# A change to a kernel

A Trainium2 kernel in raw Bass. Each change is traced through the code before it is run; then its result is given, and at the end why.

## The inputs

The reference program's inputs, by name, type and shape:

~~~text
x: float32 [16, 128, 256]
cond_2048: float32 [16, 256]
L0_cond_Wq: float32 [128, 128]
L0_cond_Wo: float32 [128, 128]
L1_cond_ada_w: float32 [256, 1536]
L1_cond_ada_b: float32 [1536]
L1_cond_qkv_w: float32 [256, 6144]
L1_cond_qkv_b: float32 [6144]
L1_cond_out_w: float32 [2048, 256]
L1_cond_out_b: float32 [256]
L1_cond_ffn_w1: float32 [256, 1024]
L1_cond_ffn_b1: float32 [1024]
L1_cond_ffn_w2: float32 [1024, 256]
L1_cond_ffn_b2: float32 [256]
~~~

## The kernel

This version passes the check below. Parts that the changes do not touch are left out, as marked.

~~~python
from contextlib import ExitStack
import concourse.bass as bass
from concourse import mybir
ALU = mybir.AluOpType
ACT = mybir.ActivationFunctionType
F32 = mybir.dt.float32
F32R = mybir.dt.float32r
I32 = mybir.dt.int32
AX_X = mybir.AxisListType.X
P = 128
B, T, DIM = 16, 128, 256
NH, DK = 8, 16
UNITS = B // 2 * 4
NEG = -1e30
H, DH = 16, 128
KT = DIM // P
INNER = H * DH
MLP = 4 * DIM
MC = MLP // P
GB = 4
NG = B // GB
GT = GB * T
ROWS_ONE = 48
EPS = 1e-6
QKV_COLS = KT * 3 * INNER
W_COLS = QKV_COLS + H * DIM
CHUNK = 1024
SC = DH ** -0.5
FFN_COLS = KT * MLP + MC * DIM
X2_COL = FFN_COLS
HID_COL = X2_COL + KT * B * T
C_AQ, C_AK, C_BH, C_RA, C_CA, C_CB, C_ID = 0, 1, 2, 3, 4, 5, 8
def wait(eng, sem, value):
    if not isinstance(value, int) or value > 0:
        eng.wait_ge(sem, value)
def build(nc, x, cond, Wq, Wo, ada_w, ada_b, qkv_w, qkv_b, out_w, out_b, ffn_w1, ffn_b1, ffn_w2, ffn_b2, consts, out):
    top = ExitStack()
    def sem(name):
        return top.enter_context(nc.semaphore(name))
    def sb(ctx, name, shape, dt=F32):
        return ctx.enter_context(nc.sbuf_tensor(name, shape, dt))
    with top:
        X = sb(top, "X", [P, B, DIM])
        w_hi = sb(top, "w_hi", [P, W_COLS], F32R)
        w_lo = sb(top, "w_lo", [P, W_COLS], F32R)
        cst = sb(top, "cst", [P, C_ID + P])
# ... lines 47 to 55 left out
        ident = cst[:, C_ID:C_ID + P]
        psum = [top.enter_context(nc.psum_tensor(f"bank{i}", [P, 512], F32)) for i in range(4)]
        ring = top.enter_context(nc.psum_tensor("ring", [P, 4, 512], F32))
# ... lines 59 to 61 left out
        kept = nc.dram_tensor("kept", (B, T, DIM), F32).ap()
# ... lines 63 to 73 left out
def first_block(nc, sem, sb, x, cond, Wq, Wo, ada_w, ada_b, qkv_w, qkv_b, out_w, out_b, ffn_b1, ffn_b2,
                consts, X, w_hi, w_lo, cst, ada, gb1, gb2, qkvb, qb_s, adab, ob, b1, b2, ident, psum, ring):
    vbank, tbank, O = psum[0], psum[1], [psum[2], psum[3]]
    with ExitStack() as ctx:
        wqo = sb(ctx, "wqo", [P, 2, P])
        wqoT = sb(ctx, "wqoT", [P, 2, P])
        wst = sb(ctx, "wst", [P, 4, P])
        cnd = sb(ctx, "cnd", [B, DIM])
        cndT = sb(ctx, "cndT", [P, KT, B])
        mb = sb(ctx, "mb", [P, 512])
        R = sb(ctx, "R", [P, 512])
        C = sb(ctx, "C", [P, 512])
        xs = sb(ctx, "xs", [P, 512])
        hs = sb(ctx, "hs", [P, 512], F32R)
        qst = sb(ctx, "qst", [P, 4, 512], F32R)
        kst = sb(ctx, "kst", [P, 4, 512], F32R)
        qst2 = sb(ctx, "qst2", [P, 512], F32R)
        mcol = sb(ctx, "mcol", [P, 4, P])
        pt = sb(ctx, "pt", [P, 2, 1024])
        V = sb(ctx, "V", [P, 4, NH, DK + 1])
        rin = sb(ctx, "rin", [P, 2, 2 * NH])
        ctxs = sb(ctx, "ctxs", [P, 4, P])
        ctxT = sb(ctx, "ctxT", [P, 512])
        stage = sb(ctx, "stage", [P, 2, CHUNK])
        l_small, l_w, l_x0, l_x, l_ada, l_mb, l_xs = (sem(n) for n in (
            "l_small", "l_w", "l_x0", "l_x", "l_ada", "l_mb", "l_xs"))
        l_st = [sem("l_st0"), sem("l_st1")]
        pe_wT, wT_done, pe_ada, ada_done, set_done, wst_done, pool_set = (sem(n) for n in (
            "pe_wT", "wT_done", "pe_ada", "ada_done", "set_done", "wst_done", "pool_set"))
        pe_proj, act_h, dve_st, pool_st, pe_s, dve_max, pe_t, dve_q2, pe_st, act_exp, pe_pv = (sem(n) for n in (
            "pe_proj", "act_h", "dve_st", "pool_st", "pe_s", "dve_max", "pe_t", "dve_q2", "pe_st", "act_exp", "pe_pv"))
        pe_v, act_v, dve_rin, dve_ctx, pe_ctxT, act_ctxT, pe_out, dve_x, dve_rc, act_hi, pool_lo = (sem(n) for n in (
            "pe_v", "act_v", "dve_rin", "dve_ctx", "pe_ctxT", "act_ctxT", "pe_out", "dve_x", "dve_rc", "act_hi",
            "pool_lo"))
        qkv_v = qkv_w.rearrange("(k p) n -> p k n", p=P)
        outw_v = out_w.rearrange("(h p) n -> p h n", p=P)
        NGR = UNITS // 4
        def run(eng, step):
            for n in range(-4, 4):
                step(n // 4, n % 4)
            with eng.Fori(1, NGR - 1) as g:
                for t in range(4):
                    step(g, t)
            for n in range(UNITS - 4, UNITS + 2):
                step(n // 4, n % 4)
        def unit(g, t, ahead):
            u = g * 4 + t + ahead
            if isinstance(u, int) and not 0 <= u < UNITS:
                return None, None
            return u, (t + ahead) % 4
        def pair(g):
            return not isinstance(g, int) or 0 <= g < NGR
        with nc.Block() as block:
            @block.sync
            def _(sp):
                sp.dma_start(cst[:, :], consts).then_inc(l_small, 16)
                sp.dma_start(wqo[:, 0, :], Wq).then_inc(l_w, 16)
                sp.dma_start(wqo[:, 1, :], Wo).then_inc(l_w, 16)
                sp.dma_start(cnd[:, :], cond).then_inc(l_w, 16)
                sp.dma_start(X[:, 0:2, :], x[0:2].rearrange("b p d -> p b d")).then_inc(l_x0, 16)
                def mask(g):
                    wait(sp, dve_rc, g)
                    src = cond[2 * g:2 * g + 2, :].rearrange("b d -> (b d)").partition_broadcast(P)
                    sp.dma_start(mb[:, :], src).then_inc(l_mb, 16)
                def statics(g):
                    wait(sp, pe_v, g)
                    sp.dma_start(xs[:, :].rearrange("p (b d) -> p b d", b=2),
                                 x[2 * g:2 * g + 2].rearrange("b p d -> p b d")).then_inc(l_xs, 16)
                mask(0)
                statics(0)
                sp.dma_start(pt[:, :, :].rearrange("p a n -> p (a n)")[:, 0:6 * DIM], ada_w[0:P, :]).then_inc(l_ada, 16)
                sp.dma_start(stage[:, :, :].rearrange("p a n -> p (a n)")[:, 0:6 * DIM],
                             ada_w[P:2 * P, :]).then_inc(l_ada, 16)
                sp.dma_start(X[:, 2:B, :], x[2:B].rearrange("b p d -> p b d")).then_inc(l_x, 16)
                for dst, src, n in ((adab, ada_b, 12), (ob, out_b, KT), (b1, ffn_b1, MC), (b2, ffn_b2, KT)):
                    sp.dma_start(dst[:, :], src.rearrange("(n p) -> p n", p=P),
                                 allow_slow_non_contiguous=True).then_inc(l_small, 16)
                sp.dma_start(qkvb[:, :, :], qkv_b.rearrange("(s h p) -> p s h", s=3, p=P),
                             allow_slow_non_contiguous=True).then_inc(l_small, 16)
                for c in range(W_COLS // CHUNK):
                    if c < 2:
                        sp.wait_ge(ada_done, 1)
                    else:
                        sp.wait_ge(pool_lo, 2 * (c - 1))
                    if c < QKV_COLS // CHUNK:
                        k, n = divmod(c, 3 * INNER // CHUNK)
                        src = qkv_v[:, k, n * CHUNK:(n + 1) * CHUNK]
                        dst = stage[:, c % 2, :]
                    else:
                        n = c - QKV_COLS // CHUNK
                        src = outw_v[:, n * 4:n * 4 + 4, :]
                        dst = stage[:, c % 2, :].rearrange("p (h n) -> p h n", h=4)
                    sp.dma_start(dst, src).then_inc(l_st[c % 2], 16)
                    if c % 2 == 1 and c // 2 + 1 < NGR:
                        mask(c // 2 + 1)
                        statics(c // 2 + 1)
            @block.gpsimd
            def _(pool):
                pool.memset(mcol[:, :, :], 0.0)
                pool.memset(wst[:, :, :], 0.0)
                pool.memset(V[:, :, :, :], 1.0).then_inc(pool_set, 1)
                def step(g, t):
                    u, j = unit(g, t, 3)
                    if u is not None:
                        if t == 1:
                            wait(pool, dve_rc, g + 2)
                        wait(pool, dve_st, u + 1)
                        pool.tensor_tensor(qst[:, j, :], qst[:, j, :].bitcast(F32), R[:, :], ALU.mult)
                        pool.tensor_tensor(kst[:, j, :], kst[:, j, :].bitcast(F32), C[:, :],
                                           ALU.mult).then_inc(pool_st, 1)
                    n, _ = unit(g, t, 0)
                    if n is not None:
                        wait(pool, act_hi, n + 1)
                        cols = bass.ds(n * 512, 512)
                        pool.tensor_tensor(w_lo[:, cols], stage[:, t // 2, t % 2 * 512:t % 2 * 512 + 512],
                                           w_hi[:, cols].bitcast(F32), ALU.subtract).then_inc(pool_lo, 1)
                run(pool, step)
            @block.tensor
            def _(pe):
                pe.wait_ge(l_small, 96)
                pe.wait_ge(l_w, 48)
                for i in range(2):
                    nc.tensor.transpose(tbank[:, i * P:(i + 1) * P], wqo[:, i, :], ident)
# ... lines 197 to 208 left out
                pe.wait_ge(ada_done, 1)
                pe.wait_ge(wst_done, 1)
                pe.wait_ge(pool_set, 1)
                pe.wait_ge(l_x0, 16)
                def values(g):
                    wait(pe, l_xs, 16 * (g + 1))
                    for bk in range(4):
                        last = nc.tensor.matmul(tbank[:, bk * P:(bk + 1) * P], xs[:, bk * P:(bk + 1) * P],
                                                wqoT[:, 0, :], start=True, stop=True)
                    last.then_inc(pe_v, 1)
                def pv(n, j, b):
                    for s in range(2):
                        for qt in range(2):
                            col = qt * 8 * (DK + 1) + (2 * j + s) * (DK + 1)
                            for kt in range(2):
                                p0 = (s * 2 + kt) * 256 + qt * P
                                last = nc.tensor.matmul(O[b][:, col:col + DK + 1], pt[:, b, p0:p0 + P],
                                                        V[:, b * 2 + kt, 2 * j + s, :], start=(kt == 0),
                                                        stop=(kt == 1))
                    last.then_inc(pe_pv, 1)
                def scores(u, ju, b):
                    wait(pe, dve_max, 2 * u + b)
                    for qt in range(2):
                        for s in range(2):
                            r = slice(64 * s, 64 * s + 64)
                            q0 = b * 256 + qt * P
                            last = nc.tensor.matmul(ring[:, s, qt * 256:qt * 256 + 256], qst[r, ju, q0:q0 + P],
                                                    kst[r, ju, b * 256:b * 256 + 256], start=True, stop=True)
                    last.then_inc(pe_s, 1)
                def shifted(u, ju, b):
                    wait(pe, act_exp, 2 * u + b)
                    for kt in range(2):
                        for s in range(2):
                            r = slice(64 * s, 64 * s + 64)
                            k0 = b * 256 + kt * P
                            last = nc.tensor.matmul(ring[:, 2 + s, kt * 256:kt * 256 + 256], kst[r, ju, k0:k0 + P],
                                                    qst2[r, b * 256:b * 256 + 256], start=True, stop=True)
                    last.then_inc(pe_st, 1)
                def step(g, t):
                    n, j = unit(g, t, 0)
                    u1, j1 = unit(g, t, 1)
                    u2, j2 = unit(g, t, 2)
                    u4, j4 = unit(g, t, 4)
                    if u1 is not None:
                        wait(pe, dve_max, 2 * u1 + 2)
                        if t == 0:
                            wait(pe, act_v, g + 1)
                        elif t == 1 and pair(g - 1):
                            wait(pe, act_ctxT, g)
                        elif t == 2 and pair(g - 1):
                            wait(pe, dve_x, g)
                        for i in range(4):
                            last = nc.tensor.transpose(tbank[:, i * P:(i + 1) * P], mcol[:, i, :], ident)
                        last.then_inc(pe_t, 1)
                    if u2 is not None:
                        wait(pe, pool_st, u2 + 1)
                        scores(u2, j2, 0)
                    if n is not None:
                        if t == 0:
                            wait(pe, act_v, g + 1)
                            wait(pe, dve_ctx, g)
                        wait(pe, act_exp, 2 * n + 1)
                        pv(n, j, 0)
                    if u1 is not None:
                        wait(pe, dve_q2, u1 + 1)
                        shifted(u1, j1, 0)
                    if t == 0 and pair(g - 1):
                        wait(pe, dve_ctx, g)
                        for i in range(4):
                            last = nc.tensor.transpose(tbank[:, i * P:(i + 1) * P], ctxs[:, i, :], ident)
                        last.then_inc(pe_ctxT, 1)
                    if t == 1 and pair(g - 1):
                        wait(pe, act_ctxT, g)
                        nc.tensor.matmul(tbank[:, :], wqoT[:, 1, :], ctxT[:, :], start=True,
                                         stop=True).then_inc(pe_out, 1)
                    if n is not None:
                        wait(pe, act_exp, 2 * n + 2)
                        pv(n, j, 1)
                    if t == 3 and pair(g + 1):
                        values(g + 1)
                    if u2 is not None:
                        scores(u2, j2, 1)
                    if u1 is not None:
                        shifted(u1, j1, 1)
                    if u4 is not None:
                        wait(pe, dve_st, u4)
                        if t == 0 and isinstance(g, int) and g == 0:
                            pe.wait_ge(l_x, 16)
                        nc.tensor.matmul(vbank[:, :].rearrange("p (b d) -> p b d", b=2), wst[:, j4, :],
                                         X[:, bass.ds(g * 2 + 2, 2), :], start=True, stop=True).then_inc(pe_proj, 1)
                run(pe, step)
            @block.scalar
            def _(act):
                def step(g, t):
                    if t == 0 and pair(g - 1):
                        wait(act, pe_ctxT, g)
                        nc.scalar.copy(ctxT[:, :], tbank[:, :]).then_inc(act_ctxT, 1)
                    u, _ = unit(g, t, 1)
                    def exponentials(b):
                        wait(act, pe_st, 2 * u + b + 1)
                        wait(act, pe_pv, 2 * (u - 1) + b + 1)
                        nc.scalar.activation(pt[:, b, :], ring[:, 2:4, :], ACT.Exp,
                                             scale=DK ** -0.5).then_inc(act_exp, 1)
                    if u is not None:
                        exponentials(0)
                    if t == 3 and pair(g + 1):
                        wait(act, pe_v, g + 2)
                        if isinstance(g, int) and g == -1:
                            act.wait_ge(pool_set, 1)
                        nc.scalar.copy(V[:, :, :, 0:DK],
                                       tbank[:, :].rearrange("p (k h d) -> p k h d", k=4, h=NH)).then_inc(act_v, 1)
                    if u is not None:
                        exponentials(1)
                    u4, _ = unit(g, t, 4)
                    if u4 is not None:
                        wait(act, pe_proj, u4 + 1)
                        nc.scalar.activation(hs[:, :], vbank[:, :], ACT.Identity,
                                             bias=cst[:, C_BH:C_BH + 1]).then_inc(act_h, 1)
                    n, _ = unit(g, t, 0)
                    if n is not None:
                        wait(act, l_st[t // 2], 16 * (g + 1))
                        nc.scalar.copy(w_hi[:, bass.ds(n * 512, 512)],
                                       stage[:, t // 2, t % 2 * 512:t % 2 * 512 + 512]).then_inc(act_hi, 1)
                run(act, step)
            @block.vector
            def _(dve):
                count = [0]
                def chain(ins):
                    count[0] += 1
                    ins.then_inc(set_done, 1)
                    dve.wait_ge(set_done, count[0])
                dve.wait_ge(pe_wT, 1)
                chain(dve.tensor_copy(wqoT[:, :, :], tbank[:, 0:256].rearrange("p (i n) -> p i n", i=2)))
                dve.tensor_copy(cndT[:, :, :], tbank[:, 256:256 + KT * B].rearrange("p (k n) -> p k n", k=KT)
                                ).then_inc(wT_done, 1)
                dve.wait_ge(pool_set, 1)
                wv = wst[:, :, :].rearrange("p j (s e d) -> p (j s) e d", s=2, d=DK)
                for slot in range(3):
                    last = dve.tensor_copy(wv[:, :, slot, :], wqoT[:, 0, :].rearrange("p (h d) -> p h d", h=NH))
                last.then_inc(wst_done, 1)
                dve.wait_ge(pe_ada, 1)
                chain(dve.tensor_tensor(ada[:, :, :], vbank[:, 0:12 * B].rearrange("p (m b) -> p m b", m=12),
                                        adab[:, :, None].to_broadcast([P, 12, B]), ALU.add))
                chain(dve.tensor_scalar(ada[:, 2:4, :], ada[:, 2:4, :], 1.0, None, ALU.add))
                chain(dve.tensor_scalar(ada[:, 8:10, :], ada[:, 8:10, :], 1.0, None, ALU.add))
                chain(dve.tensor_tensor(gb1[:, :, :], ada[:, 4:6, :], ob[:, :, None].to_broadcast([P, KT, B]), ALU.mult))
                chain(dve.tensor_tensor(gb2[:, :, :], ada[:, 10:12, :], b2[:, :, None].to_broadcast([P, KT, B]),
                                        ALU.mult))
                dve.tensor_scalar(qb_s[:, :], qkvb[:, 0, :], SC, None, ALU.mult).then_inc(ada_done, 1)
                def step(g, t):
                    if t == 0 and pair(g - 1):
                        wait(dve, pe_pv, 8 * g)
                        ov = [o[:, 0:16 * (DK + 1)].rearrange("p (h d) -> p h d", d=DK + 1) for o in O]
                        for b in range(2):
                            last = dve.reciprocal(rin[:, b, :], ov[b][:, :, DK])
                        last.then_inc(dve_rin, 1)
                        wait(dve, dve_rin, g)
                        for b in range(2):
                            last = dve.tensor_tensor(
                                ctxs[:, 2 * b:2 * b + 2, :].rearrange("p q (h d) -> p (q h) d", d=DK),
                                ov[b][:, :, 0:DK], rin[:, b, :, None].to_broadcast([P, 2 * NH, DK]), ALU.mult)
                        last.then_inc(dve_ctx, 1)
                    u, ju = unit(g, t, 1)
                    if u is not None:
                        wait(dve, pe_t, u + 1)
                        dve.tensor_tensor(qst2[:, :], tbank[:, :], qst[:, ju, :].bitcast(F32),
                                          ALU.add).then_inc(dve_q2, 1)
                    u2, _ = unit(g, t, 2)
                    def maxima(b):
                        wait(dve, pe_s, 2 * u2 + b + 1)
                        dst = mcol[:, 2 * b:2 * b + 2, :].rearrange("p q (s r) -> p s q r", s=2)[
                            :, :, :, ROWS_ONE + 1]
                        src = ring[:, 0:2, :].rearrange("p s (q k) -> p s q k", q=2)
                        dve.tensor_reduce(dst, src, AX_X, ALU.max, negate=True).then_inc(dve_max, 1)
                    if u2 is not None:
                        maxima(0)
                    if t == 1 and pair(g - 1):
                        wait(dve, pe_out, g)
                        xg = X[:, bass.ds(g * 2 - 2, 2), :]
                        dve.tensor_tensor(xg, tbank[:, :].rearrange("p (b d) -> p b d", b=2), xg,
                                          ALU.add).then_inc(dve_x, 1)
                    if t == 1 and pair(g + 1):
                        wait(dve, pool_st, 4 * g + 4)
                        wait(dve, l_mb, 16 * (g + 2))
                        dve.tensor_scalar(R[:, :], mb[:, :], cst[:, C_RA:C_RA + 1], None, ALU.mult)
                        dve.tensor_scalar(C[:, :], mb[:, :], cst[:, C_CA:C_CA + 1], cst[:, C_CB:C_CB + 1],
                                          ALU.mult, ALU.add).then_inc(dve_rc, 1)
                    u, ju = unit(g, t, 3)
                    if u is not None:
                        wait(dve, act_h, u + 1)
                        h = hs[:, :].bitcast(F32)
                        dve.scalar_tensor_tensor(qst[:, ju, :], h, cst[:, C_AQ:C_AQ + 1], vbank[:, :],
                                                 ALU.mult, ALU.add)
                        dve.scalar_tensor_tensor(kst[:, ju, :], h, cst[:, C_AK:C_AK + 1], vbank[:, :],
                                                 ALU.mult, ALU.add).then_inc(dve_st, 1)
                    if u2 is not None:
                        maxima(1)
                run(dve, step)
def layernorm(nc, sem, sb, tag, X, ada, scale0, shift0, ident, banks, xf, ffn_weights=None, save=None):
    with ExitStack() as ctx:
        xn = sb(ctx, f"xn_{tag}", [P, B, DIM])
# ... lines 410 to 416 left out
        with nc.Block() as block:
            if save:
                @block.sync
                def _(sp):
                    sp.dma_start(save[0].rearrange("b p d -> p b d"), X[:, :, :]).then_inc(save[1], 16)
            if ffn_weights:
                w1, w2, raw, w_hi, w_lo = ffn_weights
                @block.sync
                def _(sp):
                    sp.dma_start(raw[:, 0:KT * MLP].rearrange("p (k n) -> p k n", k=KT),
                                 w1.rearrange("(k p) n -> p k n", p=P)).then_inc(l_raw, 16)
                    sp.dma_start(raw[:, KT * MLP:FFN_COLS].rearrange("p (c n) -> p c n", c=MC),
                                 w2.rearrange("(c p) n -> p c n", p=P)).then_inc(l_raw, 16)
                @block.gpsimd
                def _(pool):
                    for i in range(2):
                        cols = slice(i * KT * MLP, (i + 1) * KT * MLP)
                        pool.wait_ge(act_whi, i + 1)
                        pool.tensor_tensor(w_lo[:, cols], raw[:, cols], w_hi[:, cols].bitcast(F32),
                                           ALU.subtract).then_inc(pool_wlo, 1)
            @block.tensor
            def _(pe):
                for g in range(NG):
                    for b in range(GB):
                        pe.wait_ge(dve_xn, g * GB + b + 1)
                        for k in range(KT):
                            last = nc.tensor.transpose(banks[2 * g + k][:, b * T:(b + 1) * T],
                                                       xn[:, g * GB + b, k * P:(k + 1) * P], ident)
                    last.then_inc(pe_xt, 1)
            @block.scalar
            def _(act):
                if ffn_weights:
                    act.wait_ge(l_raw, 32)
                    for i in range(2):
                        cols = slice(i * KT * MLP, (i + 1) * KT * MLP)
                        nc.scalar.copy(w_hi[:, cols], raw[:, cols]).then_inc(act_whi, 1)
                for g in range(NG):
                    act.wait_ge(pe_xt, g + 1)
                    for b in range(GB * g, GB * g + GB):
                        last = nc.scalar.activation(xf[:, 0, b * T:(b + 1) * T],
                                                    banks[2 * g][:, (b - GB * g) * T:(b - GB * g + 1) * T],
                                                    ACT.Identity, bias=ada[:, shift0, b:b + 1],
                                                    scale=ada[:, scale0, b:b + 1])
                    last.then_inc(act_m, 1)
# ... lines 461 to 463 left out
                def chain(ins):
                    count[0] += 1
                    ins.then_inc(chained, 1)
                    dve.wait_ge(chained, count[0])
# ... lines 468 to 499 left out
        last = nc.tensor.matmul(bank, w(k), x(k), start=(start and i == 0), stop=(stop and i == len(terms) - 1))
    return last
def attention(nc, sem, sb, saved, x1f, X, w_hi, w_lo, ada, gb1, qkvb, qb_s, ident, banks):
    UN = NG * H
    Qb, Kb, Vb, Sb, Tb, Ob = banks[0:6]
    Yb = banks[6:8]
    with ExitStack() as ctx:
        x1h = sb(ctx, "x1h", [P, KT, GT], F32R)
        x1l = sb(ctx, "x1l", [P, KT, GT], F32R)
        Q = sb(ctx, "Q", [P, 2, GT])
        K = sb(ctx, "K", [P, 2, GT])
        V = sb(ctx, "Vv", [P, 2, GB, 2 * DH])
# ... lines 512 to 517 left out
        sums = sb(ctx, "sums", [P, 2, GB])
# ... lines 519 to 524 left out
        def run(eng, step):
            step(-1, H - 1)
            for h in range(H):
                step(0, h)
            with eng.Fori(1, NG - 1) as g:
                for h in range(H):
                    step(g, h)
            for h in range(H):
                step(NG - 1, h)
            for h in range(4):
                step(NG, h)
        def unit(g, h, ahead):
            u = g * H + h + ahead
            if isinstance(u, int) and not 0 <= u < UN:
                return None
            return u
# ... lines 541 to 621 left out
            def _(act):
                def step(g, h):
                    n, prev, nxt = unit(g, h, 0), unit(g, h, -1), unit(g, h, 1)
                    hn = (h + 1) % H
                    if h == H - 1 and group(g + 1):
                        wait(act, pe_vv, H * (g + 1))
                        nc.scalar.copy(x1h[:, :, :], x1f[:, :, bass.ds((g + 1) * GT, GT)]).then_inc(act_x1, 1)
                    if h == 1 and group(g - 1):
                        wait(act, pe_y, H * g)
                        for b in range(GB):
                            last = nc.scalar.activation(yg[:, 0, b * T:(b + 1) * T], Yb[0][:, b * T:(b + 1) * T],
                                                        ACT.Identity, bias=gb1[:, 0, bass.ds((g - 1) * GB + b, 1)],
                                                        scale=ada[:, 4, bass.ds((g - 1) * GB + b, 1)])
                        last.then_inc(act_y, 1)
                    if n is not None:
                        wait(act, dve_mx, n + 1)
                        wait(act, pe_pt, n - 1)
                        for b in range(GB):
                            last = nc.scalar.activation(probs[:, h % 2, b, :], Sb[:, b * T:(b + 1) * T], ACT.Exp,
                                                        bias=nm[:, h % 2, b:b + 1],
                                                        accum_out=sums[:, h % 2, b:b + 1])
                        last.then_inc(act_ex, 1)
                    if prev is not None:
                        wait(act, pe_o, prev + 1)
                        nc.scalar.activation(oh[:, :], Ob[:, :], ACT.Identity,
                                             bias=qkvb[:, 2, (h - 1) % H:(h - 1) % H + 1]).then_inc(act_oh, 1)
                    if nxt is not None:
                        wait(act, pe_q, nxt + 1)
                        nc.scalar.activation(Q[:, hn % 2, :], Qb[:, :], ACT.Identity, bias=qb_s[:, hn:hn + 1],
                                             scale=SC).then_inc(act_q, 1)
                        wait(act, pe_k, nxt + 1)
                        nc.scalar.activation(K[:, hn % 2, :], Kb[:, :], ACT.Identity,
                                             bias=qkvb[:, 1, hn:hn + 1]).then_inc(act_k, 1)
                run(act, step)
# ... lines 656 to 697 left out
            def _(pool):
                def step(g, h):
                    n = unit(g, h, 0)
                    if n is not None:
                        wait(pool, dve_ri, n + 1)
                        pool.tensor_tensor(probs[:, h % 2, :, :], probs[:, h % 2, :, :],
                                           rinv[:, h % 2, :, None].to_broadcast([P, GB, T]),
                                           ALU.mult).then_inc(pool_p, 1)
                run(pool, step)
def ffn(nc, sem, sb, kept, x2f, X, w_hi, w_lo, ada, gb2, b1, ident, banks, out):
    UN = NG * MC
# ... lines 709 to 719 left out
        def run(eng, step):
            for c in range(MC - 2, MC):
                step(-1, c)
            for c in range(MC):
                step(0, c)
            with eng.Fori(1, NG - 1) as g:
                for c in range(MC):
                    step(g, c)
            for c in range(MC):
                step(NG - 1, c)
            for c in range(2):
                step(NG, c)
        def unit(g, c, ahead):
            u = g * MC + c + ahead
            if isinstance(u, int) and not 0 <= u < UN:
                return None
            return u
# ... lines 737 to 740 left out
            def _(pe):
                def step(g, c):
                    m, nxt = unit(g, c, 0), unit(g, c, 2)
                    cn = (c + 2) % MC
                    gn = g + (c + 2) // MC
                    if nxt is not None:
                        if cn == 0:
                            wait(pe, dve_x2, gn + 1)
                        wait(pe, act_g, nxt - 1)
                        products(nc, Hb[c % 2][:, :],
                                 lambda k: w_hi[:, k * MLP + cn * P:k * MLP + (cn + 1) * P],
                                 lambda k: w_lo[:, k * MLP + cn * P:k * MLP + (cn + 1) * P],
                                 lambda k: x2[0][:, k, bass.ds(gn * GT, GT)],
                                 lambda k: x2[1][:, k, bass.ds(gn * GT, GT)],
                                 True, True, range(KT)).then_inc(pe_f1, 1)
                    if m is not None:
                        wait(pe, dve_hl, m + 1)
                        if c == 0:
                            wait(pe, act_y2, g)
                            wait(pe, dve_y2, g)
                        for d in range(KT):
                            c0 = KT * MLP + c * DIM + d * P
                            last = products(nc, Yb[d][:, :], lambda k: w_hi[:, c0:c0 + P],
                                            lambda k: w_lo[:, c0:c0 + P], lambda k: hid[0][:, c % 4, :],
                                            lambda k: hid[1][:, c % 4, :], c == 0, c == MC - 1, range(1))
                        last.then_inc(pe_f2, 1)
                    if c == 1 and group(g - 1):
                        wait(pe, act_y2, g)
                        wait(pe, dve_y2, g)
                        for b in range(GB):
                            for d in range(KT):
                                last = nc.tensor.transpose(
                                    Tb[b // 2][:, b % 2 * DIM + d * P:b % 2 * DIM + (d + 1) * P],
                                    yg[:, d, b * T:(b + 1) * T], ident)
                        last.then_inc(pe_y2t, 1)
                run(pe, step)
            @block.scalar
            def _(act):
                def split(g):
                    nc.scalar.copy(x2[0][:, :, bass.ds(g * GT, GT)], x2f[:, :, bass.ds(g * GT, GT)]
                                   ).then_inc(act_x2, 1)
                def step(g, c):
                    if c == 0 and group(g - 1):
                        wait(act, pe_f2, MC * g)
                        for b in range(GB):
                            last = nc.scalar.activation(yg[:, 0, b * T:(b + 1) * T], Yb[0][:, b * T:(b + 1) * T],
                                                        ACT.Identity, bias=gb2[:, 0, bass.ds((g - 1) * GB + b, 1)],
                                                        scale=ada[:, 10, bass.ds((g - 1) * GB + b, 1)])
                        last.then_inc(act_y2, 1)
                    nxt = unit(g, c, 2)
                    if nxt is not None:
                        cn = (c + 2) % MC
                        wait(act, pe_f1, nxt + 1)
                        wait(act, dve_hl, nxt - 1)
                        nc.scalar.activation(hf[:, c % 2, :], Hb[c % 2][:, :], ACT.Gelu,
                                             bias=b1[:, cn:cn + 1]).then_inc(act_g, 1)
                        wait(act, act_g, nxt + 1)
                        nc.scalar.copy(hid[0][:, cn % 4, :], hf[:, c % 2, :]).then_inc(act_hh, 1)
                    if c == 3 and group(g + 1):
                        split(g + 1)
                split(0)
                run(act, step)
            @block.vector
            def _(dve):
                def split(g):
                    wait(dve, act_x2, g + 1)
                    dve.tensor_tensor(x2[1][:, :, bass.ds(g * GT, GT)], x2f[:, :, bass.ds(g * GT, GT)],
                                      x2[0][:, :, bass.ds(g * GT, GT)].bitcast(F32),
                                      ALU.subtract).then_inc(dve_x2, 1)
                def step(g, c):
                    if c == 0 and group(g - 1):
                        wait(dve, pe_f2, MC * g)
                        for b in range(GB):
                            last = dve.tensor_scalar(yg[:, 1, b * T:(b + 1) * T], Yb[1][:, b * T:(b + 1) * T],
                                                     ada[:, 11, bass.ds((g - 1) * GB + b, 1)],
                                                     gb2[:, 1, bass.ds((g - 1) * GB + b, 1)], ALU.mult, ALU.add)
                        last.then_inc(dve_y2, 1)
                    nxt = unit(g, c, 2)
                    if nxt is not None:
                        cn = (c + 2) % MC
                        wait(dve, act_hh, nxt + 1)
                        dve.tensor_tensor(hid[1][:, cn % 4, :], hf[:, c % 2, :], hid[0][:, cn % 4, :].bitcast(F32),
                                          ALU.subtract).then_inc(dve_hl, 1)
                    if c == 1 and group(g - 1):
                        wait(dve, pe_y2t, g)
                        for i in range(2):
                            xg = X[:, bass.ds((g - 1) * GB + 2 * i, 2), :]
                            last = dve.tensor_tensor(xg, Tb[i][:, :].rearrange("p (b d) -> p b d", b=2), xg, ALU.add)
                        last.then_inc(dve_xo, 1)
                    if c == 3 and group(g + 1):
                        split(g + 1)
                    if c == 5 and group(g):
                        dve.wait_ge(l_xk, 16)
                        xg = X[:, bass.ds(g * GB, GB), :]
                        dve.tensor_tensor(xg, xk[:, bass.ds(g * GB, GB), :], xg, ALU.add)
                split(0)
                run(dve, step)
            @block.sync
            def _(sp):
                sp.dma_start(xk[:, :, :], kept.rearrange("b p d -> p b d")).then_inc(l_xk, 16)
                for g in range(NG):
                    sp.wait_ge(dve_xo, g + 1)
                    sp.dma_start(out[g * GB:(g + 1) * GB].rearrange("b p d -> p b d"),
                                 X[:, g * GB:(g + 1) * GB, :]).then_inc(stored, 16)
                sp.wait_ge(stored, 16 * NG)
_INS = ["x", "cond_2048", "L0_cond_Wq", "L0_cond_Wo", "L1_cond_ada_w", "L1_cond_ada_b", "L1_cond_qkv_w",
# ... lines 847 to 860 left out
def kernel(**inputs):
# ... lines 862 to 867 left out
    for name in _INS:
        a = _np.ascontiguousarray(inputs[name])
        arrays[f"in_{name}_dram"] = a
        args.append(nc.dram_tensor(f"in_{name}_dram", a.shape, _mybir.dt.from_np(a.dtype), kind="ExternalInput").ap())
    arrays["stack_constants"] = constants(_np)
    args.append(nc.dram_tensor("stack_constants", (P, C_ID + P), F32, kind="ExternalInput").ap())
    out = nc.dram_tensor("out_dram", (B, T, DIM), F32, kind="ExternalOutput").ap()
# ... lines 875 to 878 left out
~~~

## The check

Each version is built for the chip and then run in the instruction-level simulator with its race detector on. The run must end, and the outputs must be finite and agree with the reference within bounds. A version can fail by a data race, a semaphore race, a deadlock, NaN or inf, wrong values, a read of memory that it has not written, or a refusal by the build. The simulator fills memory that was never written with NaN and refuses most reads of bytes that still belong to an earlier tile.

## Change 1, to the kernel above

~~~diff
--- before.py
+++ after.py
@@ -20,6 +20,7 @@
 GB = 4
 NG = B // GB
 GT = GB * T
+HP = 32
 ROWS_ONE = 48
 EPS = 1e-6
 QKV_COLS = KT * 3 * INNER
@@ -75,10 +76,8 @@
                 consts, X, w_hi, w_lo, cst, ada, gb1, gb2, qkvb, qb_s, adab, ob, b1, b2, ident, psum, ring):
     vbank, tbank, O = psum[0], psum[1], [psum[2], psum[3]]
     with ExitStack() as ctx:
-        wqo = sb(ctx, "wqo", [P, 2, P])
         wqoT = sb(ctx, "wqoT", [P, 2, P])
         wst = sb(ctx, "wst", [P, 4, P])
-        cnd = sb(ctx, "cnd", [B, DIM])
         cndT = sb(ctx, "cndT", [P, KT, B])
         mb = sb(ctx, "mb", [P, 512])
         R = sb(ctx, "R", [P, 512])
@@ -88,33 +87,38 @@
         qst = sb(ctx, "qst", [P, 4, 512], F32R)
         kst = sb(ctx, "kst", [P, 4, 512], F32R)
         qst2 = sb(ctx, "qst2", [P, 512], F32R)
-        mcol = sb(ctx, "mcol", [P, 4, P])
+        mcol = sb(ctx, "mcol", [P, 4, P], F32R)
+        identr = sb(ctx, "identr", [P, P], F32R)
         pt = sb(ctx, "pt", [P, 2, 1024])
-        V = sb(ctx, "V", [P, 4, NH, DK + 1])
+        V = sb(ctx, "V", [P, 4, NH, HP])
+        oT = sb(ctx, "oT", [P, 2, 512])
         rin = sb(ctx, "rin", [P, 2, 2 * NH])
         ctxs = sb(ctx, "ctxs", [P, 4, P])
         ctxT = sb(ctx, "ctxT", [P, 512])
+        wqo = ctxs[:, 0:2, :]
+        cnd = ctxs[0:B, 2:4, :].rearrange("p a n -> p (a n)")
         stage = sb(ctx, "stage", [P, 2, CHUNK])
         l_small, l_w, l_x0, l_x, l_ada, l_mb, l_xs = (sem(n) for n in (
             "l_small", "l_w", "l_x0", "l_x", "l_ada", "l_mb", "l_xs"))
         l_st = [sem("l_st0"), sem("l_st1")]
+        act_ident = sem("act_ident")
         pe_wT, wT_done, pe_ada, ada_done, set_done, wst_done, pool_set = (sem(n) for n in (
             "pe_wT", "wT_done", "pe_ada", "ada_done", "set_done", "wst_done", "pool_set"))
         pe_proj, act_h, dve_st, pool_st, pe_s, dve_max, pe_t, dve_q2, pe_st, act_exp, pe_pv = (sem(n) for n in (
             "pe_proj", "act_h", "dve_st", "pool_st", "pe_s", "dve_max", "pe_t", "dve_q2", "pe_st", "act_exp", "pe_pv"))
-        pe_v, act_v, dve_rin, dve_ctx, pe_ctxT, act_ctxT, pe_out, dve_x, dve_rc, act_hi, pool_lo = (sem(n) for n in (
+        pe_v, act_v, dve_rin, dve_ctx, pe_ctxT, act_ctxT, pe_out, dve_x, dve_rc, act_hi, pool_lo, act_o, pe_oT = (sem(n) for n in (
             "pe_v", "act_v", "dve_rin", "dve_ctx", "pe_ctxT", "act_ctxT", "pe_out", "dve_x", "dve_rc", "act_hi",
-            "pool_lo"))
+            "pool_lo", "act_o", "pe_oT"))
         qkv_v = qkv_w.rearrange("(k p) n -> p k n", p=P)
         outw_v = out_w.rearrange("(h p) n -> p h n", p=P)
         NGR = UNITS // 4
         def run(eng, step):
-            for n in range(-4, 4):
+            for n in range(-5, 4):
                 step(n // 4, n % 4)
-            with eng.Fori(1, NGR - 1) as g:
+            with eng.Fori(1, NGR - 2) as g:
                 for t in range(4):
                     step(g, t)
-            for n in range(UNITS - 4, UNITS + 2):
+            for n in range(UNITS - 8, UNITS + 4):
                 step(n // 4, n % 4)
         def unit(g, t, ahead):
             u = g * 4 + t + ahead
@@ -129,7 +133,7 @@
                 sp.dma_start(cst[:, :], consts).then_inc(l_small, 16)
                 sp.dma_start(wqo[:, 0, :], Wq).then_inc(l_w, 16)
                 sp.dma_start(wqo[:, 1, :], Wo).then_inc(l_w, 16)
-                sp.dma_start(cnd[:, :], cond).then_inc(l_w, 16)
+                sp.dma_start(cnd, cond).then_inc(l_w, 16)
                 sp.dma_start(X[:, 0:2, :], x[0:2].rearrange("b p d -> p b d")).then_inc(l_x0, 16)
                 def mask(g):
                     wait(sp, dve_rc, g)
@@ -163,19 +167,21 @@
                         n = c - QKV_COLS // CHUNK
                         src = outw_v[:, n * 4:n * 4 + 4, :]
                         dst = stage[:, c % 2, :].rearrange("p (h n) -> p h n", h=4)
+                    if c % 2 == 0 and c // 2 + 1 < NGR:
+                        mask(c // 2 + 1)
                     sp.dma_start(dst, src).then_inc(l_st[c % 2], 16)
                     if c % 2 == 1 and c // 2 + 1 < NGR:
-                        mask(c // 2 + 1)
                         statics(c // 2 + 1)
             @block.gpsimd
             def _(pool):
                 pool.memset(mcol[:, :, :], 0.0)
                 pool.memset(wst[:, :, :], 0.0)
-                pool.memset(V[:, :, :, :], 1.0).then_inc(pool_set, 1)
+                pool.memset(V[:, :, :, DK + 1:HP], 0.0)
+                pool.memset(V[:, :, :, DK:DK + 1], 1.0).then_inc(pool_set, 1)
                 def step(g, t):
-                    u, j = unit(g, t, 3)
+                    u, j = unit(g, t, 4)
                     if u is not None:
-                        if t == 1:
+                        if t == 0:
                             wait(pool, dve_rc, g + 2)
                         wait(pool, dve_st, u + 1)
                         pool.tensor_tensor(qst[:, j, :], qst[:, j, :].bitcast(F32), R[:, :], ALU.mult)
@@ -209,6 +215,7 @@
                 pe.wait_ge(ada_done, 1)
                 pe.wait_ge(wst_done, 1)
                 pe.wait_ge(pool_set, 1)
+                pe.wait_ge(act_ident, 1)
                 pe.wait_ge(l_x0, 16)
                 def values(g):
                     wait(pe, l_xs, 16 * (g + 1))
@@ -218,13 +225,12 @@
                     last.then_inc(pe_v, 1)
                 def pv(n, j, b):
                     for s in range(2):
-                        for qt in range(2):
-                            col = qt * 8 * (DK + 1) + (2 * j + s) * (DK + 1)
-                            for kt in range(2):
-                                p0 = (s * 2 + kt) * 256 + qt * P
-                                last = nc.tensor.matmul(O[b][:, col:col + DK + 1], pt[:, b, p0:p0 + P],
-                                                        V[:, b * 2 + kt, 2 * j + s, :], start=(kt == 0),
-                                                        stop=(kt == 1))
+                        r0, half = divmod(2 * j + s, 4)[::-1]
+                        for kt in range(2):
+                            last = nc.tensor.matmul(O[b][r0 * HP:(r0 + 1) * HP, half * 256:half * 256 + 256],
+                                                    V[:, b * 2 + kt, 2 * j + s, :],
+                                                    pt[:, b, (s * 2 + kt) * 256:(s * 2 + kt + 1) * 256],
+                                                    start=(kt == 0), stop=(kt == 1))
                     last.then_inc(pe_pv, 1)
                 def scores(u, ju, b):
                     wait(pe, dve_max, 2 * u + b)
@@ -248,17 +254,18 @@
                     n, j = unit(g, t, 0)
                     u1, j1 = unit(g, t, 1)
                     u2, j2 = unit(g, t, 2)
-                    u4, j4 = unit(g, t, 4)
+                    u5, j5 = unit(g, t, 5)
                     if u1 is not None:
                         wait(pe, dve_max, 2 * u1 + 2)
                         if t == 0:
                             wait(pe, act_v, g + 1)
-                        elif t == 1 and pair(g - 1):
+                        elif t < 3 and pair(g - 1):
+                            wait(pe, dve_ctx, 2 * g + t - 2)
+                        elif pair(g - 1):
                             wait(pe, act_ctxT, g)
-                        elif t == 2 and pair(g - 1):
-                            wait(pe, dve_x, g)
                         for i in range(4):
-                            last = nc.tensor.transpose(tbank[:, i * P:(i + 1) * P], mcol[:, i, :], ident)
+                            last = nc.tensor.matmul(tbank[:, i * P:(i + 1) * P], mcol[:, i, :], identr[:, :],
+                                                    start=True, stop=True)
                         last.then_inc(pe_t, 1)
                     if u2 is not None:
                         wait(pe, pool_st, u2 + 1)
@@ -266,41 +273,60 @@
                     if n is not None:
                         if t == 0:
                             wait(pe, act_v, g + 1)
-                            wait(pe, dve_ctx, g)
+                            wait(pe, act_o, 2 * g - 1)
                         wait(pe, act_exp, 2 * n + 1)
                         pv(n, j, 0)
                     if u1 is not None:
                         wait(pe, dve_q2, u1 + 1)
                         shifted(u1, j1, 0)
-                    if t == 0 and pair(g - 1):
-                        wait(pe, dve_ctx, g)
+                    if t < 2 and pair(g - 1):
+                        wait(pe, act_o, 2 * g + t - 1)
+                        for half in range(2):
+                            for qt in range(2):
+                                last = nc.tensor.transpose(tbank[:, (2 * qt + half) * P:(2 * qt + half + 1) * P],
+                                                           oT[:, t, (2 * half + qt) * P:(2 * half + qt + 1) * P], ident)
+                        last.then_inc(pe_oT, 1)
+                    if t == 2 and pair(g - 1):
+                        wait(pe, dve_ctx, 2 * g)
                         for i in range(4):
                             last = nc.tensor.transpose(tbank[:, i * P:(i + 1) * P], ctxs[:, i, :], ident)
                         last.then_inc(pe_ctxT, 1)
-                    if t == 1 and pair(g - 1):
+                    if t == 3 and pair(g - 1):
                         wait(pe, act_ctxT, g)
                         nc.tensor.matmul(tbank[:, :], wqoT[:, 1, :], ctxT[:, :], start=True,
                                          stop=True).then_inc(pe_out, 1)
                     if n is not None:
                         wait(pe, act_exp, 2 * n + 2)
+                        if t == 0:
+                            wait(pe, act_o, 2 * g)
                         pv(n, j, 1)
                     if t == 3 and pair(g + 1):
+                        if pair(g - 1):
+                            wait(pe, dve_x, g)
                         values(g + 1)
                     if u2 is not None:
                         scores(u2, j2, 1)
                     if u1 is not None:
                         shifted(u1, j1, 1)
-                    if u4 is not None:
-                        wait(pe, dve_st, u4)
-                        if t == 0 and isinstance(g, int) and g == 0:
+                    if u5 is not None:
+                        wait(pe, dve_st, u5)
+                        if isinstance(u5, int) and u5 == 4:
                             pe.wait_ge(l_x, 16)
-                        nc.tensor.matmul(vbank[:, :].rearrange("p (b d) -> p b d", b=2), wst[:, j4, :],
-                                         X[:, bass.ds(g * 2 + 2, 2), :], start=True, stop=True).then_inc(pe_proj, 1)
+                        gx = g + (t + 5) // 4
+                        nc.tensor.matmul(vbank[:, :].rearrange("p (b d) -> p b d", b=2), wst[:, j5, :],
+                                         X[:, bass.ds(gx * 2, 2), :], start=True, stop=True).then_inc(pe_proj, 1)
                 run(pe, step)
             @block.scalar
             def _(act):
+                act.wait_ge(l_small, 16)
+                nc.scalar.copy(identr[:, :], ident).then_inc(act_ident, 1)
+                def sums(g, b):
+                    wait(act, pe_pv, 8 * g + 7 + b)
+                    nc.scalar.copy(oT[:, b, :], O[b][:, :]).then_inc(act_o, 1)
                 def step(g, t):
                     if t == 0 and pair(g - 1):
+                        sums(g - 1, 1)
+                    if t == 2 and pair(g - 1):
                         wait(act, pe_ctxT, g)
                         nc.scalar.copy(ctxT[:, :], tbank[:, :]).then_inc(act_ctxT, 1)
                     u, _ = unit(g, t, 1)
@@ -319,9 +345,9 @@
                                        tbank[:, :].rearrange("p (k h d) -> p k h d", k=4, h=NH)).then_inc(act_v, 1)
                     if u is not None:
                         exponentials(1)
-                    u4, _ = unit(g, t, 4)
-                    if u4 is not None:
-                        wait(act, pe_proj, u4 + 1)
+                    u5, _ = unit(g, t, 5)
+                    if u5 is not None:
+                        wait(act, pe_proj, u5 + 1)
                         nc.scalar.activation(hs[:, :], vbank[:, :], ACT.Identity,
                                              bias=cst[:, C_BH:C_BH + 1]).then_inc(act_h, 1)
                     n, _ = unit(g, t, 0)
@@ -329,6 +355,8 @@
                         wait(act, l_st[t // 2], 16 * (g + 1))
                         nc.scalar.copy(w_hi[:, bass.ds(n * 512, 512)],
                                        stage[:, t // 2, t % 2 * 512:t % 2 * 512 + 512]).then_inc(act_hi, 1)
+                    if t == 3 and pair(g):
+                        sums(g, 0)
                 run(act, step)
             @block.vector
             def _(dve):
@@ -356,18 +384,6 @@
                                         ALU.mult))
                 dve.tensor_scalar(qb_s[:, :], qkvb[:, 0, :], SC, None, ALU.mult).then_inc(ada_done, 1)
                 def step(g, t):
-                    if t == 0 and pair(g - 1):
-                        wait(dve, pe_pv, 8 * g)
-                        ov = [o[:, 0:16 * (DK + 1)].rearrange("p (h d) -> p h d", d=DK + 1) for o in O]
-                        for b in range(2):
-                            last = dve.reciprocal(rin[:, b, :], ov[b][:, :, DK])
-                        last.then_inc(dve_rin, 1)
-                        wait(dve, dve_rin, g)
-                        for b in range(2):
-                            last = dve.tensor_tensor(
-                                ctxs[:, 2 * b:2 * b + 2, :].rearrange("p q (h d) -> p (q h) d", d=DK),
-                                ov[b][:, :, 0:DK], rin[:, b, :, None].to_broadcast([P, 2 * NH, DK]), ALU.mult)
-                        last.then_inc(dve_ctx, 1)
                     u, ju = unit(g, t, 1)
                     if u is not None:
                         wait(dve, pe_t, u + 1)
@@ -382,18 +398,26 @@
                         dve.tensor_reduce(dst, src, AX_X, ALU.max, negate=True).then_inc(dve_max, 1)
                     if u2 is not None:
                         maxima(0)
-                    if t == 1 and pair(g - 1):
+                    if t < 2 and pair(g - 1):
+                        wait(dve, pe_oT, 2 * g + t - 1)
+                        ov = tbank[:, :].rearrange("p (h d) -> p h d", d=HP)
+                        dve.reciprocal(rin[:, t, :], ov[:, :, DK]).then_inc(dve_rin, 1)
+                        wait(dve, dve_rin, 2 * g + t - 1)
+                        dve.tensor_tensor(ctxs[:, 2 * t:2 * t + 2, :].rearrange("p q (h d) -> p (q h) d", d=DK),
+                                          ov[:, :, 0:DK], rin[:, t, :, None].to_broadcast([P, 2 * NH, DK]),
+                                          ALU.mult).then_inc(dve_ctx, 1)
+                    if t == 3 and pair(g - 1):
                         wait(dve, pe_out, g)
                         xg = X[:, bass.ds(g * 2 - 2, 2), :]
                         dve.tensor_tensor(xg, tbank[:, :].rearrange("p (b d) -> p b d", b=2), xg,
                                           ALU.add).then_inc(dve_x, 1)
-                    if t == 1 and pair(g + 1):
+                    if t == 0 and pair(g + 1):
                         wait(dve, pool_st, 4 * g + 4)
                         wait(dve, l_mb, 16 * (g + 2))
                         dve.tensor_scalar(R[:, :], mb[:, :], cst[:, C_RA:C_RA + 1], None, ALU.mult)
                         dve.tensor_scalar(C[:, :], mb[:, :], cst[:, C_CA:C_CA + 1], cst[:, C_CB:C_CB + 1],
                                           ALU.mult, ALU.add).then_inc(dve_rc, 1)
-                    u, ju = unit(g, t, 3)
+                    u, ju = unit(g, t, 4)
                     if u is not None:
                         wait(dve, act_h, u + 1)
                         h = hs[:, :].bitcast(F32)
~~~

### Trace

1. Hunks in order:
- `HP = 32` is added.
- `wqo` and `cnd` become views of `ctxs`.
- `mcol` becomes F32R. `identr` and `oT` are new, and `V` widens to 32 columns per head.
- Semaphores `act_ident`, `act_o` and `pe_oT` are new.
- `run` now covers n = -5..3, Fori g = 1..5, and n = 24..35.
- `mask(c//2+1)` moves to even c, ahead of the stage load.
- Pool writes only V columns 16 and 17..31, and works 4 units ahead.
- PE: `mcol` goes through an F32R matmul with `identr`, and `pv` writes 32-row strips of `O[b]`. `oT` is transposed at t = 0, 1, `ctxs` at t = 2, the projection runs at t = 3, and the input projection runs 5 ahead.
- ACT: `identr` copy behind `l_small`, plus `sums`.
- DVE: normalises from `tbank` at t = 0, 1, adds the residual at t = 3, and fills R and C at t = 0.

2. Space. Growth is V +1920, oT +4096, identr +512, less 2048 for wqo and cnd, giving +4480 B. First block: 1024+2048+128+5*2048+2*8192+2048+2048+512+8192+4096+4096+128+2048+2048+8192 = 63232. Outer: X 16384, weights 131072, cst 544. The nine hidden allocations match the nine names passed (ada, gb1, gb2, qkvb, qb_s, adab, ob, b1, b2), about 1376 B by their uses. The total is 212608 against about 208 KiB. It fits narrowly, even with small padding.

3. Aliases. `wqo` and `cnd` are filled by DMAs and read by PE before `pe_wT`. DVE starts with `dve.wait_ge(pe_wT, 1)` and writes `ctxs` only from step(1,0) on. The printed order is sound; the `cnd` reads are in left-out lines.

4. `pv` layout. For j=3, s=1, `divmod(7,4)[::-1]` gives r0=3, half=1, so rows 96..127 and columns 256..511. The strip starts at a legal 0/32/64/96. Each kt pair is consecutive, so a `start=True` in the other half of the bank breaks no open sum. The stationary operand is V [128,32] (columns 0..15 by ACT, 16 and 17..31 by Pool), and the moving operand has 256 columns. All 128 rows of `O` are written over eight heads. The transposes put head h, tile qt at `tbank` column qt*256+h*32, which `ov` with d=32 reads correctly.

5. Loop indices. step(-2,3) gives u5=0 and gx=0. step(-1,3) gives u5=4, gx=1, and waits `l_x`. In the last Fori trip, g=5, t=3, u5=28. g=6, t=2 gives u5=31. Units are neither lost nor repeated.

6. Can the moved mask deadlock? mask(1) at c=0 needs `dve_rc` 1, which DVE step(-1,0) gives after mask(0). mask(2) at c=2 needs `dve_rc` 2 from DVE step(0,0), which needs `pool_st` 4 (Pool step(-1,3)) and `l_mb` 32 (mask(1)). In a middle trip g, mask(g+1) stands behind `pool_lo` 4g-2, reached in Pool step(g-1,1). No cycle appears.

7. Slots. DVE at (g,t) overwrites `qst[t]` for unit 4g+t+4. PE finished `shifted` on unit 4g+t in the previous step, before the projection whose `pe_proj` leads to `act_h`. That closes the reuse. `oT[:, 0]` is rewritten only after `pe_pv` 8g+7, issued after the transposes that read it.

8. `identr`. ACT begins with `act.wait_ge(l_small, 16)` and copies `ident`, which is a slice of `cst`. Who increments `l_small`? SP gives it 16 for `consts`, then 16 each for `adab`, `ob`, `b1`, `b2` and `qkvb`, 96 in all. Does anything hold the later five back until `consts` lands? Before them SP meets `wait(sp, dve_rc, 0)` and `wait(sp, pe_v, 0)`, which emit nothing, and otherwise only DMA starts. All six can be in flight together. The DMA page of the Trainium skill says completion is not FIFO per issuing engine, and that two in-flight DMAs on one semaphore can meet a wait before the first has landed. Sixteen can therefore be made of increments from `adab` and others while `cst` is partly unwritten. The only other printed wait on it, `pe.wait_ge(l_small, 96)`, takes the whole sum and was sound. Nothing closes this one.

9. `tbank` in steady state. At t=1 and 2 PE waits `dve_ctx` 2g-1 and 2g, at t=3 `act_ctxT` g, and before `values` `dve_x` g. At t=0 `act_v` g+1 is awaited. All counts match.

10. `tbank` in the tail. The waits at the head of the step lie under `if u1 is not None`, and at (7,3) u1=32 is None; the `dve_x` wait lies under `if t == 3 and pair(g + 1)`, and pair(8) is false. PE issues `pe_out` 7, then pv(31,3,1), then in step(8,0) waits only `act_o` 15 before the transposes. `sums(7, 0)` needs `pe_pv` 63, which precedes `pe_out` 7. DVE may still be reading `tbank` for `dve_x` 7. Likewise step(8,1) waits `act_o` 16, which needs `pe_pv` 64 but not `dve_ctx` 15, so the second transposes can overwrite what DVE reads. This is a second fault, a data race on bank 1.

11. F32R `mcol`: the maximum is a per-query shift that cancels, and it already ended in F32R `qst2`. The Trainium skill does not say whether a memset may write F32R; no verdict rests on it.

12. Weighing. Two faults stand: the partial wait on `l_small`, met in the first instructions of ACT, and the tail race on `tbank`, met at the end of the block. The first is independent of schedule in that six unordered increments face a wait for 16. The forecast is a semaphore race at `act.wait_ge(l_small, 16)`, with the data race in the tail as the alternative should that wait be let through.

Verdict before the run: it fails with a semaphore race (chance of passing: 4 in 100).

### Result

The version was refused by the build.

~~~text
AssertionError: memset: ap has dtype dt.float32r, which MEMSET cannot write (the compiler back end fails NEFF generation with NCC_IXCG864, an ISA check); memset a float32 bitcast of the access pattern instead, ap.bitcast(dt.float32), which fills it with the constant's float32 bits (a float32r matmul truncates the low 12 mantissa bits of whatever the tile holds)
  line 899, in kernel: build(nc, *args, out)
  line 61, in build: first_block(nc, sem, sb, x, cond, Wq, Wo, ada_w, ada_b, qkv_w, qkv_b, out_w, out_b, ffn_b1, ffn_b2,
  line 175, in first_block: @block.gpsimd
  line 177, in _: pool.memset(mcol[:, :, :], 0.0)
~~~

## Trying a fix

The message says that MEMSET cannot write float32r and points to `pool.memset(mcol[:, :, :], 0.0)`. The change set this off by declaring `mcol` with `F32R` while leaving that memset as it was. Step 11 left the point open. A repair must zero the same bytes through a float32 view, with `mcol` still F32R for the matmul against `identr`; zero has the same bits either way. The other printed memsets write `wst` and `V`, both F32. The refusal hides the two faults of steps 8 and 10, so they are mended as well. `act.wait_ge(l_small, 16)` must count all six loads, hence 96. In steps (8, 0) and (8, 1), `u1` is None, and the `oT` transposes need `dve_x` 7 and `dve_ctx` 15 before overwriting `tbank`.

~~~diff
--- before.py
+++ after.py
@@ -175,5 +175,5 @@
             @block.gpsimd
             def _(pool):
-                pool.memset(mcol[:, :, :], 0.0)
+                pool.memset(mcol[:, :, :].bitcast(F32), 0.0)
                 pool.memset(wst[:, :, :], 0.0)
                 pool.memset(V[:, :, :, DK + 1:HP], 0.0)
@@ -282,4 +282,8 @@
                     if t < 2 and pair(g - 1):
                         wait(pe, act_o, 2 * g + t - 1)
+                        if u1 is None and t == 0:
+                            wait(pe, dve_x, g - 1)
+                        elif u1 is None:
+                            wait(pe, dve_ctx, 2 * g - 1)
                         for half in range(2):
                             for qt in range(2):
@@ -319,5 +323,5 @@
             @block.scalar
             def _(act):
-                act.wait_ge(l_small, 16)
+                act.wait_ge(l_small, 96)
                 nc.scalar.copy(identr[:, :], ident).then_inc(act_ident, 1)
                 def sums(g, b):
~~~

The float32 view removes the refused write. SP starts all six `l_small` loads without waiting for ACT, so 96 is reachable and leaves no partial sum. DVE reaches `dve_x` 7 in step (7, 3) and `dve_ctx` 15 in step (8, 0), both without needing the PE work that now waits, so no cycle forms. No space is added. The remaining risk is a build rule for the 32-row strips of `O[b]`, the F32R operands, or a left-out use of `cnd`; a pass is likelier than not. Chance of passing: 77 in 100.

The patched version passed the check.

The run confirms the three edits together and none alone; the patched version was not run on a chip. The memset edit cures the refusal. "A repair must zero the same bytes through a float32 view" is too strong: an engine copy of float32 zeros into `mcol`, like the one ACT makes from `ident` to `identr`, would avoid the refused write as well. "must count all six loads" is false: a semaphore only for `consts` would serve, and 96 adds order for ACT. The forecast's "both without needing the PE work that now waits" is false: `dve_ctx` 15 needs `pe_oT` 15, now behind `dve_x` 7, still without a cycle.

## Why change 1 failed

The deciding rule comes from the message: a memset may not write an access pattern of dtype float32r, and the build asserts while it traces that line, before any wait counts. In the kernel before the change, `mcol` took the default dtype F32, which protected the same memset line. The float32 view fills the same bytes with zero bits, which are zero under either dtype, and the matmul still reads `mcol` as F32R.

On a chip. The build refuses this version, so no program exists and nothing reaches a chip.

The trace in hindsight. Step 11 went wrong. It met the right place and dropped it with the words "no verdict rests on it". Whether a memset may write the new dtype was left unchecked, and the precision of the maximum was discussed instead. The printed code gave a reason to stop: the diff changes the dtype of `mcol` under an unchanged memset, and no printed memset in the kernel before the change fills an F32R buffer. That does not prove a refusal, but someone who knows the dtype rule would have found it there, before anything executes.

Step 12 then ranked two run-time faults ahead of any build refusal. The hazards of step 8 (a wait for 16 on `l_small` with six DMAs in flight) and of step 10 (the tail race on `tbank`) follow from the printed waits and the DMA page. No run tested them: the first result stopped at the build, and the patched version closes both along with the memset.

To carry over. When a change turns an existing buffer into F32R, check every instruction that writes it, initialising memsets included: MEMSET cannot write float32r, though a float32 bitcast of the same access pattern can be filled.
